# A change to a kernel

A Trainium2 kernel in raw Bass for eight cores. Each change is traced through the code before it is run; then its result is given, and at the end why.

## The inputs

From the reference program:

~~~python
kernel_name = 'mk_recurrent_d1_jaxref_2048_30f04d'
~~~

The reference program's inputs, by name, type and shape, before any split over the cores:

~~~text
L0_attn_x: float32 [8, 2048, 2048]
L0_attn_Wq: float32 [2048, 2048]
L0_attn_Wk: float32 [512, 2048]
L0_attn_Wv: float32 [512, 2048]
L0_attn_Wo: float32 [2048, 2048]
L0_attn_q_norm_w: float32 [128]
L0_attn_k_norm_w: float32 [128]
L0_attn_Wrq: float32 [384, 2048]
L0_attn_Wrk: float32 [384, 2048]
L0_attn_graph_scale: float32 [12]
L0_ffn_gate_w: float32 [5632, 2048]
L0_ffn_up_w: float32 [5632, 2048]
L0_ffn_down_w: float32 [2048, 5632]
L0_ffn_gate_s: float32 [5632]
L0_ffn_up_s: float32 [5632]
L0_ffn_down_s: float32 [2048]
~~~

## The kernel

This version passes the check below. Parts that the changes do not touch are left out, as marked.

~~~python
import numpy as np
import ml_dtypes
from contextlib import ExitStack
import concourse.bass as bass
import concourse.mybir as mybir
from concourse.bass_utils import run_bass_kernel_spmd
F32 = mybir.dt.float32
BF16 = mybir.dt.bfloat16
AF = mybir.ActivationFunctionType
ALU = mybir.AluOpType
AX = mybir.AxisListType
S = 2048
E = 2048
NH = 16
NKV = 4
NGH = 12
INTER = 5632
NIC = INTER // 128
NEC = E // 128
NTT = S // 128
NG = 4
EPS_LN = 1e-5
EPS_RMS = 1e-6
INV_SQRT_D = float(1.0 / np.sqrt(128.0))
BMARGIN2 = 0.012
KB = 1024
NSLOT = 6
PIECE = 2048
P_K, P_Q, P_R, P_F = 0, 4, 20, 26
P_O = P_F + 2 * 132
N_PIECE = P_O + 64
NKU = 16
NQK = 32
NUNIT = NQK + 12
NGO = 8
NXW = 8
AHEAD = 5
NQUAD = 16 * (1 + 2 + 3 + 4)
def _ap(h, off, dims):
    return bass.AP(h, off, dims)
def quads_before(g, h):
    return 16 * sum(gg + 1 for gg in range(g)) + h * (g + 1)
def fill_range(g, q):
    if g == 0:
        return 0, 0
    n = 16 * (g + 1)
    return 64 * q // n, 64 * (q + 1) // n
def fill_tile(g, q):
    a, b = fill_range(g, q)
    return 16 * (g - 1) + b // 4 - 1 if b > a and b % 4 == 0 else None
def build_program():
    nc = bass.Bass("TRN2", target_bir_lowering=False)
    def dram(name, shape, dt, kind="ExternalInput"):
        return nc.dram_tensor(name, shape, dt, kind=kind)
    x_h = dram("x", [S, E], F32)
    wv_h = dram("wv", [4, 128, PIECE], F32)
    wk_h = dram("wk", [NKV, 128, PIECE], F32)
    wq_h = dram("wq", [NH, 128, PIECE], F32)
    wr_h = dram("wr", [6, 128, PIECE], F32)
    wg_h = dram("wg", [NIC, 128, PIECE], F32)
    wu_h = dram("wu", [NIC, 128, PIECE], F32)
    wd_h = dram("wd", [NIC, 128, PIECE], F32)
    wo_h = dram("wo", [16, 128, PIECE], F32)
    qnw_h = dram("qnw", [128, 1], F32)
    knw_h = dram("knw", [128, 1], F32)
# ... lines 66 to 77 left out
    y_h = dram("y", [S, E], F32, "ExternalOutput")
    spk_h = dram("sp_k", [NKV, 128, S], BF16, "Internal")
    spv_h = dram("sp_v", [128, NTT * 512], BF16, "Internal")
    sprk_h = dram("sp_rk", [3, 128, S], BF16, "Internal")
    sprq_h = dram("sp_rq", [3, 128, S], BF16, "Internal")
    sprqu_h = dram("sp_rqu", [128, S], BF16, "Internal")
    sprks_h = dram("sp_rks", [128, S], BF16, "Internal")
    spq_h = dram("sp_q", [NG, NH, 128, 512], BF16, "Internal")
    spg_h = dram("sp_g", [S, E], BF16, "Internal")
    bst_h = dram("b_st", [4, 6], F32, "Internal")
    with ExitStack() as L0:
        sbuf = lambda n, sh, dt: L0.enter_context(nc.sbuf_tensor(n, sh, dt))
        sem = lambda n: L0.enter_context(nc.semaphore(n))
        ident = sbuf("c_ident", [128, 128], BF16)
        rtm = sbuf("c_rtm", [128, 128], BF16)
        onesm = sbuf("c_ones", [128, 128], BF16)
# ... lines 94 to 117 left out
        at = lambda n, kb, sh, dt: nc.alloc_sbuf_tensor_at(n, sh, dt, offset=abase + kb * KB)
# ... lines 119 to 136 left out
        ut2 = at("ut2", 200, [128, 1024], F32)
        wvs = at("wvs", 176, [128, 4 * PIECE], BF16)
        uout = at("uout", 192, [128, 4 * 1024], BF16)
        rout = at("rout", 96, [128, 4 * 1024], BF16)
        kfm = at("kfm", 0, [128, NKV * S], BF16)
        vsb = at("vsb", 16, [128, NTT * 512], BF16)
        rkn = at("rkn", 32, [128, 8 * 512], BF16)
        rks = at("rks", 40, [128, 4 * 1024], BF16)
        qg = [at("qg0", 56, [128, 8 * 512], BF16), at("qg1", 88, [128, 8 * 512], BF16)]
        rqn = [at("rqn0", 48, [128, 8 * 512], BF16), at("rqn1", 96, [128, 8 * 512], BF16)]
        rqs = [at("rqs0", 180, [128, 4 * 512], BF16), at("rqs1", 104, [128, 4 * 512], BF16)]
        pt = at("pt", 108, [128, 3 * 2048], BF16)
        ob = at("ob", 120, [128, 2 * NH * 512], BF16)
        ssb = at("ssb", 152, [128, 2 * 512], F32)
        rcp = at("rcp", 156, [128, 2 * 512], F32)
        wtmp = at("wtmp", 160, [128, 2 * 512], F32)
        xw = at("xw", 164, [128, NXW * 512], F32)
        gw = at("gw", 184, [128, NXW * 512], BF16)
        with ExitStack() as PA:
            tp = PA.enter_context(nc.psum_tensor("tp", [128, E], BF16))
            vps = PA.enter_context(nc.psum_tensor("vps", [128, 2 * 512], F32))
            kps = PA.enter_context(nc.psum_tensor("kps", [128, 2 * 512], F32))
            ksm = PA.enter_context(nc.psum_tensor("k_sum", [128, 512], F32))
            krt = PA.enter_context(nc.psum_tensor("k_rot", [128, 512], F32))
        with ExitStack() as PB:
            ups = PB.enter_context(nc.psum_tensor("u_ps", [128, 2 * 1024], F32))
            sps = PB.enter_context(nc.psum_tensor("u_sum", [128, 1024], F32))
            rps = PB.enter_context(nc.psum_tensor("u_rot", [128, 1024], F32))
        with ExitStack() as PC:
            fps = PC.enter_context(nc.psum_tensor("f_ps", [128, 4096], F32))
        with ExitStack() as PD:
            dps = PD.enter_context(nc.psum_tensor("d_ps", [128, 4096], F32))
        with ExitStack() as PE_:
            sc = PE_.enter_context(nc.psum_tensor("sc", [128, 4 * 512], F32))
            ops = PE_.enter_context(nc.psum_tensor("o_ps", [128, 2 * 512], F32))
            sms = PE_.enter_context(nc.psum_tensor("sm_ps", [128, 512], F32))
            wps = PE_.enter_context(nc.psum_tensor("w_ps", [128, 512], F32))
        with ExitStack() as PF:
            fin = PF.enter_context(nc.psum_tensor("fin", [128, 4096], F32))
# ... lines 176 to 179 left out
        vM = sem("vM"); vE = sem("vE"); vS = [sem(f"vS{i}") for i in range(4)]
        kM = sem("kM"); kSq = sem("kSq"); kSm = sem("kSm"); kLn = sem("kLn"); kRs = sem("kRs")
        kH = sem("kH"); kR = sem("kR"); kT = sem("kT"); kN = sem("kN"); kNS = sem("kNS")
        kX = sem("kX"); kO = sem("kO")
        uM = sem("uM"); uSq = sem("uSq"); uSm = sem("uSm"); uLn = sem("uLn"); uRs = sem("uRs")
        uH = sem("uH"); uR = sem("uR"); uT = sem("uT"); uN = sem("uN"); uNS = sem("uNS")
        uX = sem("uX"); uO = sem("uO"); uS = [sem(f"uS{i}") for i in range(4)]
        rS = [sem(f"rS{i}") for i in range(2)]
        bA = sem("bA"); bO = sem("bO"); bL = sem("bL"); bN = sem("bN"); bD = sem("bD")
        bP = sem("bP"); bB = sem("bB")
        fG = sem("fG"); fU = sem("fU"); fSi = sem("fSi"); fH = sem("fH")
        fD = sem("fD"); dT = sem("dT"); dV = sem("dV"); gE = sem("gE")
        gS = [sem(f"gS{i}") for i in range(NGO)]
        kL = sem("kL"); qL = [sem("qL0"), sem("qL1")]; rL = [sem("rL0"), sem("rL1")]
        eC = sem("eC"); eEx = sem("eEx"); eTr = sem("eTr"); eQ = sem("eQ")
        eSc = sem("eSc"); eRc = sem("eRc"); eNo = sem("eNo")
        oW = sem("oW"); oT = sem("oT"); oV = sem("oV"); oY = sem("oY")
        wL = [sem(f"wL{i}") for i in range(NXW)]; yS = [sem(f"yS{i}") for i in range(NXW)]
        def ring_ap(i, a, n):
            o = (i % NSLOT) * PIECE + a
            return ring[:, o:o + n]
        def piece_loaded(eng, i):
            eng.wait_ge(ringL[i % NSLOT], 16 * (i // NSLOT + 1))
        def piece_source(i):
            if i < P_Q:
                return wk_h, i - P_K
            if i < P_R:
                return wq_h, i - P_Q
            if i < P_F:
                return wr_h, i - P_R
            if i < P_O:
                j = (i - P_F) % 132
                if j >= 88:
                    return wd_h, j - 88
                return (wg_h, wu_h)[j % 2], j // 2
            return wo_h, (i - P_O) % 16
        def piece_used(eng, i):
            if i < P_Q:
                eng.wait_ge(kM, NKU - 4 + i + 1)
            elif i < P_F:
                eng.wait_ge(uM, 2 * (i - P_Q + 1))
            elif i < P_O:
                half, j = (i - P_F) // 132, (i - P_F) % 132
                if j < 88:
                    eng.wait_ge((fG, fU)[j % 2], NIC * half + j // 2 + 1)
                else:
                    p, b = half * 4 + (j - 88) // 11, (j - 88) % 11
                    if b < 10:
                        eng.wait_ge(fD, 10 * p + b + 1)
                    else:
                        eng.wait_ge(dT, 8 * (p + 1))
            else:
                ge, hq = (i - P_O) // 4, (i - P_O) % 4
                if hq == 3:
                    eng.wait_ge(oT, 4 * (ge + 1))
                elif ge < 12:
                    eng.wait_ge(oW, 3 * (4 * ge + 3) + hq + 1)
                else:
                    eng.wait_ge(oW, 12 * ge + 4 * hq + 4)
        def unit(u):
            if u < NQK:
                return "q", u // 2, u % 2
            return "r", (u - NQK) // 2, u % 2
        def kv_of(h):
            return h // 4
        def load_q(eng, g, half):
            eng.dma_start(
                out=qg[half][:, :],
                in_=_ap(spq_h, (g * NH + 8 * half) * 128 * 512,
                        [[512, 128], [128 * 512, 8], [1, 512]]),
            ).then_inc(qL[half], 16)
        def load_rq(eng, g):
            b = g % 2
            for r in range(4):
                for oc in (1, 2):
                    eng.dma_start(
                        out=rqn[b][32 * r:32 * r + 32, (oc - 1) * 2048:oc * 2048],
                        in_=_ap(sprq_h, oc * 128 * S + g * 512,
                                [[S, 32], [32 * S, 4], [1, 512]]),
                    ).then_inc(rL[b], 16)
            for a in range(2):
                for k, src in enumerate((sprq_h, sprks_h)):
                    eng.dma_start(
                        out=rqs[b][64 * a + 32 * k:64 * a + 32 * k + 32, :],
                        in_=_ap(src, g * 512, [[S, 32], [32 * S, 4], [1, 512]]),
                    ).then_inc(rL[b], 16)
        with nc.Block("main") as block:
            @block.gpsimd
            def _(gpsimd):
                for i in range(4):
                    gpsimd.dma_start(
                        out=wvs[:, i * PIECE:(i + 1) * PIECE],
                        in_=_ap(wv_h, i * 128 * PIECE, [[PIECE, 128], [1, PIECE]]),
                    ).then_inc(wvL[i], 16)
                for i in range(N_PIECE):
                    if i < NSLOT:
                        gpsimd.wait_ge(aX, (2, 3, 4, 5, 8, 10)[i])
                    if i >= NSLOT:
                        piece_used(gpsimd, i - NSLOT)
                    src, j = piece_source(i)
                    gpsimd.dma_start(
                        out=ring_ap(i, 0, PIECE),
                        in_=_ap(src, j * 128 * PIECE, [[PIECE, 128], [1, PIECE]]),
                    ).then_inc(ringL[i % NSLOT], 16)
            @block.sync
            def _(sync):
                def load_x(t):
                    sync.dma_start(
                        out=xt[:, (t % 4) * E:(t % 4 + 1) * E],
                        in_=_ap(x_h, t * 128 * E, [[E, 128], [1, E]]),
                    ).then_inc(xL[t % 4], 16)
                def store_v(t):
                    sync.wait_ge(vE, t + 1)
                    sync.dma_start(
                        out=_ap(spv_h, t * 512, [[NTT * 512, 128], [1, 512]]),
                        in_=vst[:, (t % 4) * 512:(t % 4 + 1) * 512],
                    ).then_inc(vS[t % 4], 16)
                def store_k(n):
                    oc, qd = n % 4, n // 4
                    sync.wait_ge(kO, n + 1)
                    sync.dma_start(
                        out=_ap(spk_h, oc * 128 * S + qd * 512, [[S, 128], [1, 512]]),
                        in_=uout[:, (n % 4) * 1024:(n % 4) * 1024 + 512],
                    ).then_inc(uS[n % 4], 16)
                def load_angles(qd):
                    for dst, src in ((cosf, cosf_h), (sinf, sinf_h)):
                        sync.dma_start(out=dst[:, qd * 512:(qd + 1) * 512],
                                       in_=_ap(src, qd * 512, [[S, 128], [1, 512]])
                                       ).then_inc(csL, 16)
# ... lines 309 to 366 left out
                def store_g(n):
                    hh, e, t = n // 32, n // 8 % 4, n % 8
                    sync.wait_ge(gE, n + 1)
                    sync.dma_start(
                        out=_ap(spg_h, (hh * 8 + t) * 128 * E + e * 512, [[E, 128], [1, 512]]),
                        in_=gout[:, (n % NGO) * 512:(n % NGO + 1) * 512],
                    ).then_inc(gS[n % NGO], 16)
                for n in range(64):
                    store_g(n)
                sync.wait_ge(dT, 64)
                load_q(sync, 0, 1)
                load_rq(sync, 1)
                def load_w(i):
                    e, t = i // 4 % 4, i // 16 * 4 + i % 4
                    s = i % NXW
                    if i >= NXW:
                        sync.wait_ge(yS[s], 16 * (i // NXW))
                    sync.dma_start(
                        out=xw[:, s * 512:(s + 1) * 512],
                        in_=_ap(x_h, t * 128 * E + e * 512, [[E, 128], [1, 512]]),
                    ).then_inc(wL[s], 16)
                    sync.dma_start(
                        out=gw[:, s * 512:(s + 1) * 512],
                        in_=_ap(spg_h, t * 128 * E + e * 512, [[E, 128], [1, 512]]),
                    ).then_inc(wL[s], 16)
                def store_y(i):
                    e, t = i // 4 % 4, i // 16 * 4 + i % 4
                    s = i % NXW
                    sync.wait_ge(oY, i + 1)
                    sync.dma_start(
                        out=_ap(y_h, t * 128 * E + e * 512, [[E, 128], [1, 512]]),
                        in_=xw[:, s * 512:(s + 1) * 512],
                    ).then_inc(yS[s], 16)
                    if i + AHEAD < 64:
                        load_w(i + AHEAD)
                for i in range(NGO):
                    sync.wait_ge(gS[i], 16 * (64 // NGO))
                for i in range(AHEAD):
                    load_w(i)
                for g in range(NG):
                    for q in range(16 * (g + 1)):
                        if q == 0 and g >= 1:
                            sync.wait_ge(eQ, quads_before(g, 0))
                            load_q(sync, g, 1)
                            if g + 1 < NG:
                                load_rq(sync, g + 1)
                        if q == 8 * (g + 1) and g + 1 < NG:
                            sync.wait_ge(eQ, quads_before(g, 8))
                            load_q(sync, g + 1, 0)
                        i = fill_tile(g, q)
                        if i is not None:
                            store_y(i)
                for i in range(48, 64):
                    store_y(i)
                for i in range(NXW):
                    sync.wait_ge(yS[i], 16 * (64 // NXW))
            @block.tensor
            def _(tensor):
                tensor.wait_ge(iI, 16)
                def transposes(t):
                    tensor.wait_ge(aX, t + 1)
                    for hf in range(2):
                        if t >= 1:
                            tensor.wait_ge(aE, 2 * (t - 1) + hf + 1)
                        for j in range(8 * hf, 8 * hf + 8):
                            mm = tensor.transpose(
                                tp[:, j * 128:(j + 1) * 128],
                                xnt[:, (t % 2) * E + j * 128:(t % 2) * E + (j + 1) * 128],
                                ident[:, :])
                        mm.then_inc(aT, 1)
# ... lines 437 to 449 left out
                def k_sums(n):
                    po = (n % 2) * 1024
                    tensor.wait_ge(kSq, n + 1)
                    if n >= 1:
                        tensor.wait_ge(kLn, n)
                    tensor.matmul(ksm[:, :], onesm[:, :], usq[:, po:po + 512],
                                  start=True, stop=True).then_inc(kSm, 1)
                def k_rot(n):
                    po = (n % 2) * 1024
                    tensor.wait_ge(kH, n + 1)
                    if n >= 1:
                        tensor.wait_ge(kX, n)
                    tensor.matmul(krt[:, :], rtm[:, :], uhat[:, po:po + 512],
                                  start=True, stop=True).then_inc(kR, 1)
                def k_nsum(n):
                    po = (n % 2) * 1024
                    tensor.wait_ge(kN, n + 1)
                    tensor.wait_ge(kT, n + 1)
                    tensor.matmul(krt[:, :], onesm[:, :], usq2[:, po:po + 512],
                                  start=True, stop=True).then_inc(kNS, 1)
# ... lines 470 to 579 left out
                for half in range(2):
# ... lines 581 to 603 left out
                    for e in range(4):
                        p = half * 4 + e
                        for b in range(11):
                            pc = fb + 88 + e * 11 + b
                            piece_loaded(tensor, pc)
                            if e == 0:
                                tensor.wait_ge(fH, NIC * half + 4 * b + 4)
                            for t in range(8):
                                if b == 0:
                                    if e == 0:
                                        tensor.wait_ge((fSi, fH)[t // 2 % 2],
                                                       NIC * half + 43 + t // 4)
                                    else:
                                        tensor.wait_ge(dV, 8 * (p - 1) + t + 1)
                                for i in range(4):
                                    ic = 4 * b + i
                                    mm = tensor.matmul(
                                        dps[:, t * 512:(t + 1) * 512],
                                        hfm[:, ic * 1024 + t * 128:ic * 1024 + (t + 1) * 128],
                                        ring_ap(pc, i * 512, 512),
                                        start=(ic == 0), stop=(ic == NIC - 1))
                                if b == 10:
                                    mm.then_inc(dT, 1)
                            if b < 10:
                                mm.then_inc(fD, 1)
                def scores(g, h, i, k):
                    kv = kv_of(h)
                    cols = [128 * c if i == g else 0 for c in range(4)]
                    outs = []
                    for c in range(4):
                        o0 = c * 512 + (cols[c] if c % 2 == 0 else 0)
                        outs.append(sc[:, o0:o0 + 512 - cols[c]])
                    for a in range(2):
                        if k == 0:
                            tensor.wait_ge(dV, 56 + 2 * a + 2)
                        else:
                            tensor.wait_ge(eEx, 2 * (k - 1) + a + 1)
                    if h < 4:
                        for c in range(4):
                            a = c % 2
                            kc = h * 1024 + (2 * i + c // 2) * 128
                            tensor.matmul(
                                outs[c], rks[64 * a:64 * a + 64, kc:kc + 128],
                                rqs[g % 2][64 * a:64 * a + 64,
                                           h * 512 + cols[c]:(h + 1) * 512],
                                start=True, stop=False)
                    elif h < NGH:
                        for c in range(4):
                            kc = (h - 4) * 512 + i * 128
                            tensor.matmul(
                                outs[c], rkn[32 * c:32 * c + 32, kc:kc + 128],
                                rqn[g % 2][32 * c:32 * c + 32,
                                           (h - 4) * 512 + cols[c]:(h - 3) * 512],
                                start=True, stop=False)
                    for c in range(4):
                        j = 4 * i + c
                        mm = tensor.matmul(
                            outs[c],
                            kfm[:, kv * S + j * 128:kv * S + (j + 1) * 128],
                            qg[h // 8][:, h % 8 * 512 + cols[c]:(h % 8 + 1) * 512],
                            start=(h >= NGH), stop=True)
                        if c % 2 == 1:
                            mm.then_inc(eC, 1)
                def weighted_values(g, h, i, k):
                    x = 16 * g + h
                    kv = kv_of(h)
                    slot = (k % 3) * 2048
                    for which in range(2):
                        if i == 0 and which == 0:
                            if x < 2:
                                tensor.wait_ge(dV, 56 + 4 + x + 1)
                            else:
                                tensor.wait_ge(eNo, x - 1)
                        if i == 0 and which == 1:
                            if x == 0:
                                tensor.wait_ge(dV, 63)
                            else:
                                tensor.wait_ge(eSc, x)
                        for c in range(4):
                            if which == 0 and c % 2 == 0:
                                if i == g:
                                    tensor.wait_ge(eTr, 2 * x + c // 2 + 1)
                                else:
                                    tensor.wait_ge(eEx, 2 * k + c // 2 + 1)
                            n0 = 128 * c if i == g else 0
                            off = slot + ((0, 512, 1024, 1280)[c] if i == g else 512 * c)
                            j = 4 * i + c
                            mm = tensor.matmul(
                                ops[:, (x % 2) * 512 + n0:(x % 2 + 1) * 512]
                                if which == 0 else sms[:, n0:512],
                                vsb[:, j * 512 + kv * 128:j * 512 + (kv + 1) * 128]
                                if which == 0 else onesm[:, :],
                                pt[:, off:off + 512 - n0],
                                start=(j == 0), stop=(j == 4 * g + 3))
                    mm.then_inc(eQ, 1)
                def project(g, e, t, hq, out):
                    if t == 0:
                        piece_loaded(tensor, P_O + 16 * g + e * 4 + hq)
                    if e == 0 and t == 0:
                        tensor.wait_ge(eNo, 16 * g + 4 * hq + 4)
                    for hi in range(4):
                        h = 4 * hq + hi
                        lo = (g % 2) * NH * 512 + h * 512 + t * 128
                        mm = tensor.matmul(
                            out, ob[:, lo:lo + 128],
                            ring_ap(P_O + 16 * g + e * 4 + hq, hi * 512, 512),
                            start=(h == 0), stop=(h == NH - 1))
                    mm.then_inc(oT if hq == 3 else oW, 1)
                tensor.wait_ge(kL, 16 * 50)
                pending = None
                k = 0
                for g in range(NG):
                    tensor.wait_ge(rL[g % 2], 16 * 12 * (g // 2 + 1))
                    for h in range(NH):
                        if h % 8 == 0:
                            tensor.wait_ge(qL[h // 8], 16 * (g + 1))
                        for i in range(g + 1):
                            scores(g, h, i, k)
                            if pending is not None:
                                weighted_values(*pending)
                            pending = (g, h, i, k)
                            k += 1
                            for w in range(*fill_range(g, h * (g + 1) + i)):
                                n = 16 * (g - 1) + w // 4
                                if w % 4 == 0:
                                    if n == 0:
                                        tensor.wait_ge(dV, 64)
                                    else:
                                        tensor.wait_ge(oV, n)
                                project(g - 1, w // 16, w // 4 % 4, w % 4, wps[:, :])
                weighted_values(*pending)
                for e in range(4):
                    for hq in range(4):
                        for t in range(4):
                            if hq == 0:
                                if e == 0 and t % 2 == 0:
                                    tensor.wait_ge(eEx, 2 * (NQUAD - 1) + t // 2 + 1)
                                elif e == 1 and t < 2:
                                    tensor.wait_ge(eNo, 63 + t)
                                elif e == 1:
                                    tensor.wait_ge((eSc, oV)[t - 2], (64, 48)[t - 2])
                                elif e >= 2:
                                    tensor.wait_ge(oV, 48 + 4 * (e - 2) + t + 1)
                            bank = 4 * (e % 2) + t
                            project(3, e, t, hq, fin[:, bank * 512:(bank + 1) * 512])
            @block.scalar
            def _(scalar):
                scalar.wait_ge(cst, 1)
                def evac_v(t):
                    scalar.wait_ge(vM, t + 1)
                    if t >= 4:
                        scalar.wait_ge(vS[t % 4], 16 * (t // 4))
                    scalar.copy(vst[:, (t % 4) * 512:(t % 4 + 1) * 512],
                                vps[:, (t % 2) * 512:(t % 2 + 1) * 512]).then_inc(vE, 1)
                def evac_t(t):
                    for hf in range(2):
                        scalar.wait_ge(aT, 2 * t + hf + 1)
                        scalar.copy(
                            _ap(xn, 8 * hf * S + t * 128, [[NEC * S, 128], [S, 8], [1, 128]]),
                            _ap(tp, hf * 1024, [[E, 128], [128, 8], [1, 128]]),
                        ).then_inc(aE, 1)
                def inverse_std(t):
                    o = (t % 4) * 32
                    scalar.wait_ge(aS, t + 1)
                    scalar.activation(lnst[:, o + 26:o + 27], lnst[:, o + 25:o + 26], AF.Ln,
                                      bias=EPS_LN)
                    scalar.drain()
                    scalar.activation(lnst[:, o + 27:o + 28], lnst[:, o + 26:o + 27], AF.Exp,
                                      scale=-0.5).then_inc(aR, 1)
                def k_square(n):
                    po = (n % 2) * 1024
                    scalar.wait_ge(kM, n + 1)
                    if n >= 2:
                        scalar.wait_ge(kSm, n - 1)
                    scalar.activation(usq[:, po:po + 512], kps[:, (n % 2) * 512:(n % 2 + 1) * 512],
                                      AF.Square).then_inc(kSq, 1)
                def k_inverse(n):
                    po = (n % 2) * 1024
                    scalar.wait_ge(kSm, n + 1)
                    scalar.activation(uln[:, 0:512], ksm[:, :], AF.Ln, bias=EPS_RMS,
                                      scale=1.0 / 128.0).then_inc(kLn, 1)
                    scalar.drain()
                    if n >= 2:
                        scalar.wait_ge(kH, n - 1)
                    scalar.activation(urs[:, po:po + 512], uln[:, 0:512], AF.Exp,
                                      scale=-0.5).then_inc(kRs, 1)
                def k_square2(n):
                    po = (n % 2) * 1024
                    scalar.wait_ge(kH, n + 1)
                    if n >= 2:
                        scalar.wait_ge(kNS, n - 1)
                    scalar.activation(usq2[:, po:po + 512], uhat[:, po:po + 512],
                                      AF.Square).then_inc(kN, 1)
# ... lines 797 to 901 left out
                def reciprocals(x):
                    so = (x % 2) * 512
                    scalar.wait_ge(eSc, x + 1)
                    if x >= 2:
                        scalar.wait_ge(eNo, x - 1)
                    scalar.activation(rcp[:, so:so + 512], ssb[:, so:so + 512], AF.Ln)
                    scalar.drain()
                    scalar.activation(rcp[:, so:so + 512], rcp[:, so:so + 512], AF.Exp,
                                      scale=-1.0).then_inc(eRc, 1)
                scalar.wait_ge(bB, 1)
                k = 0
                last = None
                for g in range(NG):
                    for h in range(NH):
                        col = 4 * h + g
                        for i in range(g + 1):
                            for a in range(2):
                                scalar.wait_ge(eC, 2 * k + a + 1)
                                if k >= 3:
                                    scalar.wait_ge(eQ, k - 2)
                                lo, n = 0, 1024
                                if i == g:
                                    lo, n = ((0, 896), (256, 384))[a]
                                scalar.activation(
                                    pt[:, (k % 3) * 2048 + a * 1024:
                                       (k % 3) * 2048 + a * 1024 + n],
                                    sc[:, a * 1024 + lo:a * 1024 + lo + n], AF.Exp,
                                    bias=bneg[:, col:col + 1]).then_inc(eEx, 1)
                            k += 1
                            if last is not None and i == 0:
                                reciprocals(last)
                        last = 16 * g + h
                reciprocals(last)
            @block.vector
            def _(vector):
                for i, v in enumerate((EPS_LN, EPS_RMS, 1e-30, BMARGIN2)):
                    mset = vector.memset(actcst[:, i:i + 1], v)
                mset.then_inc(cst, 1)
                def constants():
                    vector.wait_ge(iL, 16 * 10)
                    vector.tensor_scalar(qnw_eff[:, :], qnw[:, :], INV_SQRT_D, None, ALU.mult)
                    vector.tensor_scalar(gs_half[:, :], gs_cols[:, 0:1], 0.5, None, ALU.mult)
                    vector.scalar_tensor_tensor(gsb[:, :], gsb[:, :], -1.0, gsb[:, :],
                                                ALU.mult, ALU.max)
                def stats(t):
                    o = (t % 4) * 32
                    vector.wait_ge(xL[t % 4], 16 * (t // 4 + 1))
                    for c in range(4):
                        vector.bn_stats(
                            lnst[:, o + 6 * c:o + 6 * c + 6],
                            xt[:, (t % 4) * E + c * 512:(t % 4) * E + (c + 1) * 512])
                    vector.drain()
                    vector.bn_aggr(lnst[:, o + 24:o + 26], lnst[:, o:o + 24]).then_inc(aS, 1)
                def layer_norm(t):
                    o = (t % 4) * 32
                    vector.wait_ge(aR, t + 1)
                    if t >= 2:
                        vector.wait_ge(aT, 2 * (t - 1))
                    vector.drain()
                    vector.tensor_scalar(
                        xnt[:, (t % 2) * E:(t % 2 + 1) * E], xt[:, (t % 4) * E:(t % 4 + 1) * E],
                        lnst[:, o + 24:o + 25], lnst[:, o + 27:o + 28],
                        ALU.subtract, ALU.mult).then_inc(aX, 1)
# ... lines 965 to 987 left out
                def k_max(n):
                    vector.wait_ge(kNS, n + 1)
                    col = (n % 4) * 4 + n // 4
                    vector.reduce_max(kvmax2[:, col:col + 1], krt[:, :], AX.X).then_inc(kX, 1)
# ... lines 992 to 1007 left out
                def unit_max(v):
                    kind, oc, hh = unit(v)
                    vector.wait_ge(uNS, v + 1)
                    if kind == "q":
                        dst = maxq2[:, 4 * oc + 2 * hh:4 * oc + 2 * hh + 2]
                        src = _ap(rps, 0, [[1024, 128], [512, 2], [1, 512]])
                    else:
                        dst = rst[:, v - NQK:v - NQK + 1]
                        src = rps[:, :]
                    vector.reduce_max(dst, src, AX.X).then_inc(uX, 1)
# ... lines 1018 to 1092 left out
                for half in range(2):
                    for ic in range(NIC):
# ... lines 1095 to 1098 left out
                        vector.scalar_tensor_tensor(
                            hfm[:, ic * 1024:(ic + 1) * 1024],
                            fps[:, p * 2048 + 1024:p * 2048 + 2048], ups_c[:, ic:ic + 1],
                            sg[:, p * 1024:(p + 1) * 1024], ALU.mult, ALU.mult).then_inc(fH, 1)
                    for n in range(32 * half, 32 * half + 32):
                        e, t = n // 8 % 4, n % 8
                        vector.wait_ge(dT, n + 1)
                        if n >= 2:
                            vector.wait_ge(gE, n - 1)
                        vector.tensor_tensor(
                            dtmp[:, (n % 2) * 512:(n % 2 + 1) * 512],
                            dps[:, t * 512:(t + 1) * 512],
                            downs_b[:, e * 512:(e + 1) * 512], ALU.mult).then_inc(dV, 1)
                def evacuate(x):
                    g, h = x // 16, x % 16
                    so = (x % 2) * 512
                    vector.wait_ge(eQ, quads_before(g, h + 1))
                    if x >= 2:
                        vector.wait_ge(eRc, x - 1)
                    vector.tensor_copy(ssb[:, so:so + 512], sms[:, :]).then_inc(eSc, 1)
                def normalise(x):
                    g, h = x // 16, x % 16
                    so = (x % 2) * 512
                    oo = (g % 2) * NH * 512 + h * 512
                    vector.wait_ge(eRc, x + 1)
                    if g >= 2 and h == 0:
                        vector.wait_ge(oT, 16 * (g - 1))
                    vector.tensor_tensor(ob[:, oo:oo + 512], ops[:, so:so + 512],
                                         rcp[:, so:so + 512], ALU.mult).then_inc(eNo, 1)
                def output(i, acc):
                    s = i % NXW
                    vector.wait_ge(oT, i + 1)
                    vector.wait_ge(wL[s], 32 * (i // NXW + 1))
                    vector.tensor_tensor(
                        wtmp[:, (i % 2) * 512:(i % 2 + 1) * 512], acc,
                        gw[:, s * 512:(s + 1) * 512], ALU.mult).then_inc(oV, 1)
                    vector.drain()
                    vector.tensor_tensor(
                        xw[:, s * 512:(s + 1) * 512],
                        wtmp[:, (i % 2) * 512:(i % 2 + 1) * 512],
                        xw[:, s * 512:(s + 1) * 512], ALU.add).then_inc(oY, 1)
                k = 0
                last = None
                for g in range(NG):
                    for h in range(NH):
                        for i in range(g + 1):
                            if last is not None and i == 0:
                                evacuate(last)
                            if i == g:
                                po = (k % 3) * 2048
                                for a in range(2):
# ... lines 1150 to 1152 left out
                                    vector.tensor_tensor(
                                        blocks, blocks,
                                        _ap(tri, 0, [[128, 128], [0, 2], [1, 128]]),
                                        ALU.mult).then_inc(eTr, 1)
                            if last is not None and i == 0:
                                normalise(last)
                            n = fill_tile(g, h * (g + 1) + i)
                            if n is not None:
                                output(n, wps[:, :])
                            k += 1
                        last = 16 * g + h
                evacuate(last)
                normalise(last)
                for n in range(48, 64):
                    bank = 4 * (n // 4 % 2) + n % 4
                    output(n, fin[:, bank * 512:(bank + 1) * 512])
    return nc
def r_stores(r):
    n = 0
    for q in range(r % 2, r + 1, 2):
        n += 2 if (q // 2) % 3 == 0 else 1
    return n
def _prep_host(inputs):
    f32 = np.float32
# ... lines 1177 to 1217 left out
def kernel(**inputs):
    shared = _prep_host(inputs)
    x = np.asarray(inputs["L0_attn_x"], np.float32)
    nc = build_program()
    in_maps = []
    for c in range(8):
        m = dict(shared)
        m["x"] = np.ascontiguousarray(x[c])
        in_maps.append(m)
    res = run_bass_kernel_spmd(nc, in_maps, core_ids=list(range(8)))
    return np.stack([res.results[c]["y"] for c in range(8)], axis=0)
~~~

## The check

Each version is built for the chip and then run in the instruction-level simulator with its race detector on. The run must end, and the outputs must be finite and agree with the reference within bounds. A version can fail by a data race, a semaphore race, a deadlock, NaN or inf, wrong values, a read of memory that it has not written, or a refusal by the build. The simulator fills memory that was never written with NaN and refuses most reads of bytes that still belong to an earlier tile.

## Change 1, to the kernel above

~~~diff
--- before.py
+++ after.py
@@ -33,21 +33,23 @@
 NQK = 32
 NUNIT = NQK + 12
 NGO = 8
-NXW = 8
-AHEAD = 5
+NXW = 12
+AHEAD = 9
 NQUAD = 16 * (1 + 2 + 3 + 4)
 def _ap(h, off, dims):
     return bass.AP(h, off, dims)
-def quads_before(g, h):
-    return 16 * sum(gg + 1 for gg in range(g)) + h * (g + 1)
-def fill_range(g, q):
-    if g == 0:
+def group_of(p):
+    return NG - 1 - p
+def quads_before(p, h):
+    return 16 * sum(group_of(pp) + 1 for pp in range(p)) + h * (group_of(p) + 1)
+def fill_range(p, q):
+    if p == 0:
         return 0, 0
-    n = 16 * (g + 1)
+    n = 16 * (group_of(p) + 1)
     return 64 * q // n, 64 * (q + 1) // n
-def fill_tile(g, q):
-    a, b = fill_range(g, q)
-    return 16 * (g - 1) + b // 4 - 1 if b > a and b % 4 == 0 else None
+def fill_tile(p, q):
+    a, b = fill_range(p, q)
+    return 16 * (p - 1) + b // 4 - 1 if b > a and b % 4 == 0 else None
 def build_program():
     nc = bass.Bass("TRN2", target_bir_lowering=False)
     def dram(name, shape, dt, kind="ExternalInput"):
@@ -84,6 +86,7 @@
     sprks_h = dram("sp_rks", [128, S], BF16, "Internal")
     spq_h = dram("sp_q", [NG, NH, 128, 512], BF16, "Internal")
     spg_h = dram("sp_g", [S, E], BF16, "Internal")
+    spo_h = dram("sp_o", [16, 128, PIECE], BF16, "Internal")
     bst_h = dram("b_st", [4, 6], F32, "Internal")
     with ExitStack() as L0:
         sbuf = lambda n, sh, dt: L0.enter_context(nc.sbuf_tensor(n, sh, dt))
@@ -144,14 +147,14 @@
         rks = at("rks", 40, [128, 4 * 1024], BF16)
         qg = [at("qg0", 56, [128, 8 * 512], BF16), at("qg1", 88, [128, 8 * 512], BF16)]
         rqn = [at("rqn0", 48, [128, 8 * 512], BF16), at("rqn1", 96, [128, 8 * 512], BF16)]
-        rqs = [at("rqs0", 180, [128, 4 * 512], BF16), at("rqs1", 104, [128, 4 * 512], BF16)]
+        rqs = [at("rqs0", 176, [128, 4 * 512], BF16), at("rqs1", 104, [128, 4 * 512], BF16)]
         pt = at("pt", 108, [128, 3 * 2048], BF16)
         ob = at("ob", 120, [128, 2 * NH * 512], BF16)
         ssb = at("ssb", 152, [128, 2 * 512], F32)
         rcp = at("rcp", 156, [128, 2 * 512], F32)
         wtmp = at("wtmp", 160, [128, 2 * 512], F32)
-        xw = at("xw", 164, [128, NXW * 512], F32)
-        gw = at("gw", 184, [128, NXW * 512], BF16)
+        xw = at("xw", 180, [128, NXW * 512], F32)
+        gw = at("gw", 164, [128, NXW * 512], BF16)
         with ExitStack() as PA:
             tp = PA.enter_context(nc.psum_tensor("tp", [128, E], BF16))
             vps = PA.enter_context(nc.psum_tensor("vps", [128, 2 * 512], F32))
@@ -193,7 +196,7 @@
         kL = sem("kL"); qL = [sem("qL0"), sem("qL1")]; rL = [sem("rL0"), sem("rL1")]
         eC = sem("eC"); eEx = sem("eEx"); eTr = sem("eTr"); eQ = sem("eQ")
         eSc = sem("eSc"); eRc = sem("eRc"); eNo = sem("eNo")
-        oW = sem("oW"); oT = sem("oT"); oV = sem("oV"); oY = sem("oY")
+        oC = sem("oC"); oW = sem("oW"); oT = sem("oT"); oV = sem("oV"); oY = sem("oY")
         wL = [sem(f"wL{i}") for i in range(NXW)]; yS = [sem(f"yS{i}") for i in range(NXW)]
         def ring_ap(i, a, n):
             o = (i % NSLOT) * PIECE + a
@@ -212,7 +215,7 @@
                 if j >= 88:
                     return wd_h, j - 88
                 return (wg_h, wu_h)[j % 2], j // 2
-            return wo_h, (i - P_O) % 16
+            return spo_h, (i - P_O) % 16
         def piece_used(eng, i):
             if i < P_Q:
                 eng.wait_ge(kM, NKU - 4 + i + 1)
@@ -242,14 +245,15 @@
             return "r", (u - NQK) // 2, u % 2
         def kv_of(h):
             return h // 4
-        def load_q(eng, g, half):
+        def load_q(eng, p, half):
             eng.dma_start(
                 out=qg[half][:, :],
-                in_=_ap(spq_h, (g * NH + 8 * half) * 128 * 512,
+                in_=_ap(spq_h, (group_of(p) * NH + 8 * half) * 128 * 512,
                         [[512, 128], [128 * 512, 8], [1, 512]]),
             ).then_inc(qL[half], 16)
-        def load_rq(eng, g):
-            b = g % 2
+        def load_rq(eng, p):
+            b = p % 2
+            g = group_of(p)
             for r in range(4):
                 for oc in (1, 2):
                     eng.dma_start(
@@ -276,11 +280,19 @@
                         gpsimd.wait_ge(aX, (2, 3, 4, 5, 8, 10)[i])
                     if i >= NSLOT:
                         piece_used(gpsimd, i - NSLOT)
+                    if i == P_O:
+                        gpsimd.wait_ge(oC, 16 * 16)
                     src, j = piece_source(i)
                     gpsimd.dma_start(
                         out=ring_ap(i, 0, PIECE),
                         in_=_ap(src, j * 128 * PIECE, [[PIECE, 128], [1, PIECE]]),
                     ).then_inc(ringL[i % NSLOT], 16)
+                    if P_F <= i < P_F + 80 and i % 5 == P_F % 5:
+                        o = (i - P_F) // 5 * 128 * PIECE
+                        gpsimd.dma_start(
+                            out=_ap(spo_h, o, [[PIECE, 128], [1, PIECE]]),
+                            in_=_ap(wo_h, o, [[PIECE, 128], [1, PIECE]]),
+                        ).then_inc(oC, 16)
             @block.sync
             def _(sync):
                 def load_x(t):
@@ -377,7 +389,7 @@
                 load_q(sync, 0, 1)
                 load_rq(sync, 1)
                 def load_w(i):
-                    e, t = i // 4 % 4, i // 16 * 4 + i % 4
+                    e, t = i // 4 % 4, group_of(i // 16) * 4 + i % 4
                     s = i % NXW
                     if i >= NXW:
                         sync.wait_ge(yS[s], 16 * (i // NXW))
@@ -390,7 +402,7 @@
                         in_=_ap(spg_h, t * 128 * E + e * 512, [[E, 128], [1, 512]]),
                     ).then_inc(wL[s], 16)
                 def store_y(i):
-                    e, t = i // 4 % 4, i // 16 * 4 + i % 4
+                    e, t = i // 4 % 4, group_of(i // 16) * 4 + i % 4
                     s = i % NXW
                     sync.wait_ge(oY, i + 1)
                     sync.dma_start(
@@ -403,17 +415,18 @@
                     sync.wait_ge(gS[i], 16 * (64 // NGO))
                 for i in range(AHEAD):
                     load_w(i)
-                for g in range(NG):
-                    for q in range(16 * (g + 1)):
-                        if q == 0 and g >= 1:
-                            sync.wait_ge(eQ, quads_before(g, 0))
-                            load_q(sync, g, 1)
-                            if g + 1 < NG:
-                                load_rq(sync, g + 1)
-                        if q == 8 * (g + 1) and g + 1 < NG:
-                            sync.wait_ge(eQ, quads_before(g, 8))
-                            load_q(sync, g + 1, 0)
-                        i = fill_tile(g, q)
+                for p in range(NG):
+                    n = group_of(p) + 1
+                    for q in range(16 * n):
+                        if q == 0 and p >= 1:
+                            sync.wait_ge(eQ, quads_before(p, 0))
+                            load_q(sync, p, 1)
+                            if p + 1 < NG:
+                                load_rq(sync, p + 1)
+                        if q == 8 * n and p + 1 < NG:
+                            sync.wait_ge(eQ, quads_before(p, 8))
+                            load_q(sync, p + 1, 0)
+                        i = fill_tile(p, q)
                         if i is not None:
                             store_y(i)
                 for i in range(48, 64):
@@ -626,8 +639,9 @@
                                     mm.then_inc(dT, 1)
                             if b < 10:
                                 mm.then_inc(fD, 1)
-                def scores(g, h, i, k):
+                def scores(p, h, i, k):
                     kv = kv_of(h)
+                    g = group_of(p)
                     cols = [128 * c if i == g else 0 for c in range(4)]
                     outs = []
                     for c in range(4):
@@ -644,7 +658,7 @@
                             kc = h * 1024 + (2 * i + c // 2) * 128
                             tensor.matmul(
                                 outs[c], rks[64 * a:64 * a + 64, kc:kc + 128],
-                                rqs[g % 2][64 * a:64 * a + 64,
+                                rqs[p % 2][64 * a:64 * a + 64,
                                            h * 512 + cols[c]:(h + 1) * 512],
                                 start=True, stop=False)
                     elif h < NGH:
@@ -652,7 +666,7 @@
                             kc = (h - 4) * 512 + i * 128
                             tensor.matmul(
                                 outs[c], rkn[32 * c:32 * c + 32, kc:kc + 128],
-                                rqn[g % 2][32 * c:32 * c + 32,
+                                rqn[p % 2][32 * c:32 * c + 32,
                                            (h - 4) * 512 + cols[c]:(h - 3) * 512],
                                 start=True, stop=False)
                     for c in range(4):
@@ -664,8 +678,9 @@
                             start=(h >= NGH), stop=True)
                         if c % 2 == 1:
                             mm.then_inc(eC, 1)
-                def weighted_values(g, h, i, k):
-                    x = 16 * g + h
+                def weighted_values(p, h, i, k):
+                    g = group_of(p)
+                    x = 16 * p + h
                     kv = kv_of(h)
                     slot = (k % 3) * 2048
                     for which in range(2):
@@ -696,41 +711,42 @@
                                 pt[:, off:off + 512 - n0],
                                 start=(j == 0), stop=(j == 4 * g + 3))
                     mm.then_inc(eQ, 1)
-                def project(g, e, t, hq, out):
+                def project(p, e, t, hq, out):
                     if t == 0:
-                        piece_loaded(tensor, P_O + 16 * g + e * 4 + hq)
+                        piece_loaded(tensor, P_O + 16 * p + e * 4 + hq)
                     if e == 0 and t == 0:
-                        tensor.wait_ge(eNo, 16 * g + 4 * hq + 4)
+                        tensor.wait_ge(eNo, 16 * p + 4 * hq + 4)
                     for hi in range(4):
                         h = 4 * hq + hi
-                        lo = (g % 2) * NH * 512 + h * 512 + t * 128
+                        lo = (p % 2) * NH * 512 + h * 512 + t * 128
                         mm = tensor.matmul(
                             out, ob[:, lo:lo + 128],
-                            ring_ap(P_O + 16 * g + e * 4 + hq, hi * 512, 512),
+                            ring_ap(P_O + 16 * p + e * 4 + hq, hi * 512, 512),
                             start=(h == 0), stop=(h == NH - 1))
                     mm.then_inc(oT if hq == 3 else oW, 1)
                 tensor.wait_ge(kL, 16 * 50)
                 pending = None
                 k = 0
-                for g in range(NG):
-                    tensor.wait_ge(rL[g % 2], 16 * 12 * (g // 2 + 1))
+                for p in range(NG):
+                    n_i = group_of(p) + 1
+                    tensor.wait_ge(rL[p % 2], 16 * 12 * (p // 2 + 1))
                     for h in range(NH):
                         if h % 8 == 0:
-                            tensor.wait_ge(qL[h // 8], 16 * (g + 1))
-                        for i in range(g + 1):
-                            scores(g, h, i, k)
+                            tensor.wait_ge(qL[h // 8], 16 * (p + 1))
+                        for i in range(n_i):
+                            scores(p, h, i, k)
                             if pending is not None:
                                 weighted_values(*pending)
-                            pending = (g, h, i, k)
+                            pending = (p, h, i, k)
                             k += 1
-                            for w in range(*fill_range(g, h * (g + 1) + i)):
-                                n = 16 * (g - 1) + w // 4
+                            for w in range(*fill_range(p, h * n_i + i)):
+                                n = 16 * (p - 1) + w // 4
                                 if w % 4 == 0:
                                     if n == 0:
                                         tensor.wait_ge(dV, 64)
                                     else:
                                         tensor.wait_ge(oV, n)
-                                project(g - 1, w // 16, w // 4 % 4, w % 4, wps[:, :])
+                                project(p - 1, w // 16, w // 4 % 4, w % 4, wps[:, :])
                 weighted_values(*pending)
                 for e in range(4):
                     for hq in range(4):
@@ -911,7 +927,8 @@
                 scalar.wait_ge(bB, 1)
                 k = 0
                 last = None
-                for g in range(NG):
+                for p in range(NG):
+                    g = group_of(p)
                     for h in range(NH):
                         col = 4 * h + g
                         for i in range(g + 1):
@@ -930,7 +947,7 @@
                             k += 1
                             if last is not None and i == 0:
                                 reciprocals(last)
-                        last = 16 * g + h
+                        last = 16 * p + h
                 reciprocals(last)
             @block.vector
             def _(vector):
@@ -1110,19 +1127,19 @@
                             dps[:, t * 512:(t + 1) * 512],
                             downs_b[:, e * 512:(e + 1) * 512], ALU.mult).then_inc(dV, 1)
                 def evacuate(x):
-                    g, h = x // 16, x % 16
+                    p, h = x // 16, x % 16
                     so = (x % 2) * 512
-                    vector.wait_ge(eQ, quads_before(g, h + 1))
+                    vector.wait_ge(eQ, quads_before(p, h + 1))
                     if x >= 2:
                         vector.wait_ge(eRc, x - 1)
                     vector.tensor_copy(ssb[:, so:so + 512], sms[:, :]).then_inc(eSc, 1)
                 def normalise(x):
-                    g, h = x // 16, x % 16
+                    p, h = x // 16, x % 16
                     so = (x % 2) * 512
-                    oo = (g % 2) * NH * 512 + h * 512
+                    oo = (p % 2) * NH * 512 + h * 512
                     vector.wait_ge(eRc, x + 1)
-                    if g >= 2 and h == 0:
-                        vector.wait_ge(oT, 16 * (g - 1))
+                    if p >= 2 and h == 0:
+                        vector.wait_ge(oT, 16 * (p - 1))
                     vector.tensor_tensor(ob[:, oo:oo + 512], ops[:, so:so + 512],
                                          rcp[:, so:so + 512], ALU.mult).then_inc(eNo, 1)
                 def output(i, acc):
@@ -1139,7 +1156,8 @@
                         xw[:, s * 512:(s + 1) * 512], ALU.add).then_inc(oY, 1)
                 k = 0
                 last = None
-                for g in range(NG):
+                for p in range(NG):
+                    g = group_of(p)
                     for h in range(NH):
                         for i in range(g + 1):
                             if last is not None and i == 0:
@@ -1156,11 +1174,11 @@
                                         ALU.mult).then_inc(eTr, 1)
                             if last is not None and i == 0:
                                 normalise(last)
-                            n = fill_tile(g, h * (g + 1) + i)
+                            n = fill_tile(p, h * (g + 1) + i)
                             if n is not None:
                                 output(n, wps[:, :])
                             k += 1
-                        last = 16 * g + h
+                        last = 16 * p + h
                 evacuate(last)
                 normalise(last)
                 for n in range(48, 64):
~~~

### Trace

1. The hunks, in order.
- Constants: `NXW` 8→12, `AHEAD` 5→9. These size `xw`, `gw`, `wL`, `yS` and set the slot index `i % NXW`.
- New `group_of(p) = 3 - p`. `quads_before`, `fill_range` and `fill_tile` now take the position p.
- New DRAM tensor `spo_h`, bf16.
- SBUF: `rqs0` 180→176, `xw` 164→180 (24 KiB), `gw` 184→164 (12 KiB).
- New semaphore `oC`.
- `piece_source` returns `spo_h` for pieces from `P_O` on.
- `load_q` and `load_rq` take the source from `group_of(p)` and the buffer from `p % 2`.
- gpsimd: 16 DMAs `wo_h`→`spo_h` on `oC`, and one wait `oC >= 256`.
- `load_w` and `store_y`: row tile from `group_of(i // 16)`.
- The sync, tensor, scalar and vector attention loops run over p. Buffers and counters go by p, data by g.
- Unchanged but dependent on `NXW`: `sync.wait_ge(yS[i], 16 * (64 // NXW))`.

2. Filler counts. `quads_before(p, 0)` gives 0, 64, 112, 144, and the total is 144+16 = 160 = `NQUAD`. Does `fill_tile` still report every tile once?
- p=1: n=48, and b = 64(q+1)//48 runs 1, 2, 4, 5, 6, 8. At q+1 = 3m, b = 4m, so tiles 0..15 all appear.
- p=2: n=32, b = 2(q+1), a multiple of 4 at every odd q, tiles 16..31.
- p=3: n=16, b = 4(q+1), tiles 32..47.
No step exceeds 4 or jumps a multiple of 4. The `oT`, `oV` and `oY` counts are those of the old order.

3. Could the filler deadlock on `eNo`? At p=3, q=0 the tensor engine runs `scores`, `weighted_values(2,15,..)`, then `project(2,0,0,hq)` for hq 0..3. hq=3 waits `eNo >= 32+16 = 48`, which is `normalise(47)`.
- Vector at p=3, h=0: `evacuate(47)` waits `eQ >= quads_before(2,16) = 144`, issued just before.
- The triangle multiplies need the exps of k=144, which need `eC` from the scores already issued and `eQ >= 142`.
- Scalar then runs `reciprocals(47)`, needing `eSc >= 48` and `eNo >= 46`. `normalise(47)` follows.
The chain completes. At p=1, hq=3 is w=3, reached at q=2, long after `normalise(15)` at q=0.

4. `ob` reuse. `normalise(32)` waits `oT >= 16` and sits on vector at p=2, h=1. All 16 tiles of p=0 were projected during p=1. `normalise(48)` waits `oT >= 32`, met during p=2. Both halves of `ob` are guarded.

5. Weight ring in the filler. The pieces for one e are `P_O + 16p + 4e + 0..3`, four live in six slots. `piece_used` is indexed by ge, which follows position and not group, so its `oW`/`oT` values still match `project`.

6. `spo_h`: who writes it before the first read? For i = 26, 31, …, 101, `i % 5 == 1` holds and `(i - P_F)//5` runs 0..15: sixteen pieces, sixteen increments of 16, total 256.
- The first read is piece `P_O` = 290, behind `gpsimd.wait_ge(oC, 16 * 16)`.
- 256 is the full count of all sixteen DMAs, so a partial mix of increments cannot meet it.
- The copy casts f32 to bf16. The Trainium skill, DMA: Bandwidth & Descriptors, ties a cast during DMA to the GpSimd queue, which issues it here.
- The values reaching the ring are the bf16 rounding of `wo_h`.

7. Query loads. `load_q(sync, p, 1)` waits `eQ >= quads_before(p, 0)`, and `load_q(sync, p+1, 0)` waits `eQ >= quads_before(p, 8)`. For p=0 the second is 32, the end of head 7 at four quads per head. `load_rq(sync, p+1)` into buffer (p+1)%2 follows the end of p−1. The first calls for p=0, half 0, are in left-out lines and go through the changed helpers. Those lines cannot be traced further.

8. SBUF layout in KiB: `wtmp` 160–164, `gw` 164–176, `rqs0` 176–180, `xw` 180–204. These do not overlap each other. `ut2` already ends at 204, so the arena does not grow. `rqs0` now lies over `wvs` (176–192), as it did at 180, and `xw` lies over `wvs`, `uout` and `ut2`, all early-phase buffers. The first `load_w` follows `sync.wait_ge(dT, 64)` and the full `gS` waits. The offsets of `hfm`, `gout`, `dtmp`, `sg` and the time of the first `rqs0` load are left out.

9. `xw`/`gw` ring with 12 slots.
- Loads 0..8 go first. `store_y(i)` issues `load_w(i+9)`.
- `load_w(12)`, after `store_y(3)`, waits `yS[0] >= 16`, from `store_y(0)`.
- `load_w(36)`, slot 0, waits `yS[0] >= 48`: stores 0, 12, 24.
- `load_w(63)`, slot 3, is issued after `store_y(54)` and waits `yS[3] >= 80`: stores 3, 15, 27, 39, 51.
Each wait names store i−12, issued three stores earlier, so there is no cycle. `output(i)` waits `wL[s] >= 32*(i//12+1)`, the full count of both loads. `gw` reuse is covered because the store followed `oY`, which follows the `gw` read through `vector.drain()`. The in-loop waits hold.

10. The final waits. `64 // NXW` was 8 with 8 slots, exact. Now it is 5, so each slot waits `yS[i] >= 80`.
- Slots 4..11 carry five stores each (slot 4: 4, 16, 28, 40, 52), total 80, exact.
- Slots 0..3 carry six: slot 0 has 0, 12, 24, 36, 48, 60, total 96.
Is the wait for 80 on slot 0 clean? `load_w(60)`, issued after `store_y(51)`, already waited `yS[0] >= 80`. So store 48 is complete before store 60 is issued, and the increments are not mixed between two DMAs in flight. The final wait passes at once on a value reached earlier. Slots 1..3 follow the same pattern through `load_w(61..63)`.

11. Consequence. Nothing printed waits for stores 60, 61, 62, 63. They are the last four DMAs on sync and write `y` row tiles 0..3, columns 1536–2047 (e=3, `group_of(3)*4 + t`). The last waits, slots 4..11, cover only stores 52..59. The Trainium skill, DMA: Bandwidth & Descriptors, states that HWDGE completion is not FIFO per issuing engine and that only the full increment means the data landed. The sync stream therefore ends with four output stores possibly in flight, and their increments of `yS[0..3]` from 80 to 96 are ordered with no wait. This is a real gap. No printed instruction touches those `y` bytes or `xw` slots afterwards, so no second access forms a data race inside the program. What the block's end does with outstanding DMAs, the Trainium skill does not say.

12. Weighing. Steps 2–9 show no deadlock, wrong index or unwritten read. The one defect is structural and present on every schedule: the closing wait on `yS[0..3]` names 80 while a sixth store per slot is outstanding and still raising the semaphore. Its increments are unordered with that wait and with the end of the kernel. Of the failure kinds, this fits a semaphore race best, ahead of NaN in the last `y` columns if the run ends before the stores land. A pass remains plausible, since the wait itself is met by earlier, ordered increments and the simulator may finish outstanding DMAs. The forecast is a semaphore race on `yS` at the kernel's tail.

Verdict before the run: it fails with a semaphore race (chance of passing: 45 in 100).

### Result

The version failed with a semaphore race.

~~~text
SemaphoreRace: The program ends on core 0 but no engine of the core is ordered after these semaphore increments. Wait for each on core 0 before the program ends (a plain Pool drain also waits for Pool's own DMAs):
  semaphore $212 yS0: SP (I-1514) (incremented it to 96)
  semaphore $213 yS1: SP (I-1516) (incremented it to 96)
  semaphore $214 yS2: SP (I-1518) (incremented it to 96)
  semaphore $215 yS3: SP (I-1520) (incremented it to 96)
~~~

## Trying a fix

Steps 10 and 11 of the trace found this fault. The message names `yS0` to `yS3`, each raised to 96 by the last SP stores, 60 to 63, while `16 * (64 // NXW)` stops at 80. The closing wait on each slot has to name that slot's own number of stores.

~~~diff
--- before.py
+++ after.py
@@ -433,5 +433,5 @@
                     store_y(i)
                 for i in range(NXW):
-                    sync.wait_ge(yS[i], 16 * (64 // NXW))
+                    sync.wait_ge(yS[i], 16 * ((63 - i) // NXW + 1))
             @block.tensor
             def _(tensor):
~~~

For slots 0 to 3, `(63 - i) // 12 + 1` gives 6 and a wait for 96; for slots 4 to 11 it gives 5 and a wait for 80. Twelve slots then account for 64 stores, so every increment is waited for and none of the waits is out of reach. No buffer or other count changes. The risk left is a second fault in values or in left-out lines, such as the time of the first `rqs0` load; the race report names only these four semaphores. Chance of passing: 91 in 100.

The patched version passed the check.

The pass confirms that the closing waits now cover all 64 stores and that no other fault stops the check; the patched version was not run on a chip. The patch cures the fault. It adds a wait for stores 60 to 63 alone, since slots 4 to 11 keep their old count. It gives up nothing of the change: the twelve slots, `AHEAD = 9` and the reversed group order stay.

## Why change 1 failed

The deciding rule comes from the message: some engine of the core has to be ordered after every semaphore increment by a DMA before the program ends. Before the change, `NXW = 8` divided 64, so each slot carried eight stores and `16 * (64 // NXW)` was the full count of 128.

Whether the missing waits would do harm on a chip is unsettled (not run).

The trace in hindsight. Steps 10 and 11 decided it, and both hold on the stores that no wait covers. Step 1 errs in a detail that the verdict does not rest on: `load_q` takes its buffer from `half` (`qg[half]`), and only `load_rq` takes it from `p % 2`.

The result settles the doubt of step 12, that the simulator "may finish outstanding DMAs": the check refuses unordered DMA increments at the program's end. The patched version differs from the failing one only in the closing wait, and its pass bears out the conclusions of steps 2 to 9 in the simulator.

Step 3 rested on the left-out waits of the triangle multiplies. Step 7 rested on the left-out first loads. Step 8 rested on left-out offsets and on "all early-phase buffers".

To carry over. When a change alters the slot count of a ring with one DMA semaphore per slot, recount the stores of each slot and compare them with the closing waits. A count such as `64 // NXW` is exact only when the slot count divides the total.
